# A change to a kernel

A Trainium2 kernel in raw Bass. Each change is traced through the code before it is run; then its result is given, and at the end why.

## The inputs

From the reference program:

~~~python
kernel_name = 'mk_metaformer_d1_conv_nchw384_r2_16ce35'
~~~

The reference program's inputs, by name, type and shape:

~~~text
x: float32 [16, 192, 32, 32]
L0_conv_temperature: float32 [8, 1, 1]
L0_conv_qkv_w: float32 [576, 192]
L0_conv_qkv_b: float32 [576]
L0_conv_proj_w: float32 [192, 192]
L0_conv_proj_b: float32 [192]
L0_ffn_gate_w: float32 [192, 4]
L0_ffn_gate_b: float32 [4]
L0_ffn_w1: float32 [4, 192, 768]
L0_ffn_b1: float32 [4, 768]
L0_ffn_w2: float32 [4, 768, 192]
L0_ffn_b2: float32 [4, 192]
~~~

## The kernel

This version passes the check below. Parts that the changes do not touch are left out, as marked.

~~~python
from contextlib import ExitStack
import concourse.bass as bass
from concourse import mybir
F32 = mybir.dt.float32
F16 = mybir.dt.float16
I32 = mybir.dt.int32
ALU = mybir.AluOpType
ACT = mybir.ActivationFunctionType
AX = mybir.AxisListType
B, C, NTOK = 16, 192, 1024
NH, HD = 8, 24
P = 128
HC = C // 2
NT = NTOK // P
HALF = 512
QKV = 3 * C
QCOLS = QKV // 2
NE, HID = 4, 4 * C
NK = HID // P
WSCALE = 64.0
EXP_RANGE = 60.0
KROWS = 4 * HD + 1
GH = NH // 2
UNITS = NH * NT
PRING = 8
QRING = 2
LN1_EPS, LN2_EPS, NORM_EPS = 1e-6, 1e-5, 1e-12
MAGIC = 1597463007.0
PRODUCTS = [(0, 0, P), (1, 1, P), (2, 2, P), (0, 3, P), (1, 4, 64)]
class Steps:
    def __init__(self, eng, sem, base=0):
        self.eng, self.sem, self.base, self.n = eng, sem, base, 0
    def mark(self, ins):
        ins.then_inc(self.sem, 1)
        self.n += 1
        return self.n
    def wait(self, n):
        self.eng.wait_ge(self.sem, self.base + n)
    def now(self, ins):
        self.wait(self.mark(ins))
def rsqrt(eng, steps, v, y, t):
    steps.now(eng.tensor_scalar(t.bitcast(I32), v.bitcast(I32), 1, None, ALU.logical_shift_right))
    steps.now(eng.tensor_scalar(y.bitcast(I32), t.bitcast(I32), -1.0, MAGIC, ALU.mult, ALU.add))
    for _ in range(3):
        steps.now(eng.scalar_tensor_tensor(t, y, -0.5, y, ALU.mult, ALU.mult))
        steps.now(eng.tensor_tensor(t, t, v, ALU.mult))
        steps.now(eng.scalar_tensor_tensor(y, t, 1.5, y, ALU.add, ALU.mult))
def mean_and_var(eng, steps, stats, mean, var, t, eps):
    steps.mark(eng.tensor_tensor(mean, stats[:, :, 1], stats[:, :, 4], ALU.add))
    steps.mark(eng.tensor_tensor(t, stats[:, :, 1], stats[:, :, 4], ALU.subtract))
    steps.now(eng.tensor_tensor(var, stats[:, :, 2], stats[:, :, 5], ALU.add))
    steps.mark(eng.tensor_scalar(mean, mean, 0.5, 0.0, ALU.mult, ALU.add))
    steps.mark(eng.tensor_scalar(t, t, 0.5, 0.0, ALU.mult, ALU.add))
    steps.now(eng.tensor_scalar(var, var, 1.0 / C, eps, ALU.mult, ALU.add))
    steps.now(eng.tensor_tensor(t, t, t, ALU.mult))
    steps.now(eng.tensor_tensor(var, var, t, ALU.add))
def post_order():
    out = []
    for r in range(NT + 2):
        out += [(k, r - lag) for lag, k in enumerate("abc") if 0 <= r - lag < NT]
    return out
ROUND0, ROUND = 13, 5
POST_SLOTS = [(2, 3, 4), (0, 2), (0, 2), (0, 2), (0, 2), (0, 2), (0, 2), (0, 2), (0, 1)]
def unit_jobs():
    post = iter(post_order())
    jobs = {u: [("x", u)] for u in range(NT)}
    for u in range(NT, ROUND0):
        jobs[u] = [next(post)]
    jobs[ROUND0 - 1].append(("n", 0))
    for r in range(NT + 1):
        u = ROUND0 + ROUND * r
        if r < NT:
            jobs[u] = [("u", r)]
            jobs[u + 1] = [("v", r)]
        if r + 1 < NT:
            jobs[u + 2] = [("n", r + 1)]
        if r > 0:
            jobs[u + 3] = [("q", r - 1)]
            jobs[u + 4] = [("k", r - 1)]
        for v in POST_SLOTS[r]:
            jobs.setdefault(u + v, []).insert(0, next(post))
    assert next(post, None) is None
    return jobs
JOBS = unit_jobs()
NPRE = sum(k not in "abc" for js in JOBS.values() for k, _ in js)
NPOST = sum(k in "abc" for js in JOBS.values() for k, _ in js)
POOL_STEPS = 8 + 2 * NT
PRE_STEPS = 64
POST_STEPS = 8
def job_base(img):
    if isinstance(img, int) and img <= 0:
        return NPRE * (img + 1)
    if isinstance(img, int) and img == B:
        return job_base(B - 1) + NPOST
    return 2 * NPRE + (NPRE + NPOST) * (img - 1)
def has_pre(img):
    return not isinstance(img, int) or img + 1 < B
def has_post(img):
    return not isinstance(img, int) or img >= 1
def jobs_at(img, u):
    return [(k, t) for k, t in JOBS.get(u, []) if (has_post(img) if k in "abc" else has_pre(img))]
def job_index(img, key):
    n = 0
    for u in range(UNITS):
        for j in jobs_at(img, u):
            if j == key:
                return n
            n += 1
    raise KeyError(key)
def attention_phase(nc, ctx, x, temp, qkv_w, qkv_b, proj_w, proj_b, x1_tokens):
    def sb(name, shape, dt=F32):
        return ctx.enter_context(nc.sbuf_tensor(name, shape, dt))
    def sem(name):
        return ctx.enter_context(nc.semaphore(name))
# ... lines 115 to 121 left out
    bias_proj = sb("bias_proj", [P, C])
    temps = sb("temps", [P, NH])
    shift = sb("shift", [P, 2, NH])
    x_in = sb("x_in", [HC, 2, NTOK])
    x_tok = sb("x_tok", [P, NT, C])
    x_res = sb("x_res", [P, 2, NT, C])
    stats = sb("stats", [P, NT, 6])
    mean = sb("mean", [P, NT])
    var = sb("var", [P, NT])
    rstd = sb("rstd", [P, NT])
    tmp8 = sb("tmp8", [P, NT])
    xn = sb("xn", [P, C])
    xn_split = sb("xn_split", [P, 2, 2 * C], F16)
    xn_t = sb("xn_t", [P, 2, 3, P], F16)
    qk = sb("qk", [P, NT, 2 * NH, HD])
    qk_sq = sb("qk_sq", [P, 2 * NH, HD])
    sumsq = sb("sumsq", [P, NT, 2 * NH])
    inv_norm = sb("inv_norm", [P, NT, 2 * NH])
    minus_half = sb("minus_half", [P, 2 * NH])
    head_scale = sb("head_scale", [P, 2 * NH])
    qk_split = sb("qk_split", [P, QRING, 2 * NH, 4, HD], F16)
    v_aug = sb("v_aug", [P, 2, NT, NH, 32])
    stacks = sb("stacks", [KROWS, 2, 2, NH, NTOK], F16)
    probs = sb("probs", [P, PRING, NTOK])
# ... lines 146 to 154 left out
    ps_s = ctx.enter_context(nc.psum_tensor("ps_s", [P, 2, 2, HALF], F32))
    ps_o = ctx.enter_context(nc.psum_tensor("ps_o", [P, 2, HALF], F32))
    ps_m = ctx.enter_context(nc.psum_tensor("ps_m", [P, 2, HALF], F32))
# ... lines 158 to 165 left out
    with nc.Block() as block:
        @block.sync
        def _(sp):
            wv = qkv_w.rearrange("(j r) c -> r j c", r=HC)
            sp.dma_start(w_src[:, :, 0:C], wv).then_inc(s_wload, 16)
            sp.dma_start(w_src[:, :, C:2 * C], wv).then_inc(s_wload, 16)
            sp.dma_start(p_src, proj_w.rearrange("(j r) c -> r j c", r=HC)).then_inc(s_wload, 16)
            sp.dma_start(bias_qkv[:, :], qkv_b.rearrange("(a n) -> a n", a=1).to_broadcast([P, QKV])).then_inc(s_bload, 16)
            sp.dma_start(bias_proj[:, :], proj_b.rearrange("(a n) -> a n", a=1).to_broadcast([P, C])).then_inc(s_bload, 16)
            sp.dma_start(temps[:, :], temp.rearrange("h a b -> (a b) h").to_broadcast([P, NH])).then_inc(s_bload, 16)
        @block.gpsimd
        def _(pool):
            pool.memset(ident[:, :], 0.0).then_inc(s_zero, 1)
            pool.memset(ident16[:, :], 0.0).then_inc(s_zero, 1)
            pool.wait_ge(s_zero, 2)
            for m in (ident, ident16):
                pool.affine_select(out=m[:, :], in_=m[:, :], compare_op=ALU.not_equal, fill=1.0, base=0,
                                   pattern=[[-1, P]], channel_multiplier=1).then_inc(s_const, 1)
            own = Steps(pool, s_const, 2)
            own.now(pool.memset(v_aug[:, :, :, :, HD:HD + 1], 1.0))
            own.now(pool.memset(v_aug[:, :, :, :, HD + 1:32], 0.0))
            for par in range(2):
                own.now(pool.memset(stacks[KROWS - 1:KROWS, par, 0, :, :], 1.0))
            pool.memset(x1[:, 0, 0:1], 0.0).then_inc(s_x1_free, 16)
        @block.tensor
        def _(pe):
            pe.wait_ge(s_const, 1)
            pe.wait_ge(s_wload, 48)
            n = 0
            for s, lo in ((0, 0), (1, P), (2, 64)):
                for j in range(6):
                    if n >= 2:
                        pe.wait_ge(s_wt_free, n - 1)
                    pe.transpose(ps_m[:, n % 2, 0:HC], w_src[:, j, lo:lo + P], ident[0:HC, 0:HC]).then_inc(s_wt, 1)
                    n += 1
            for k in range(2):
                for j in range(2):
                    pe.wait_ge(s_wt_free, n - 1)
                    pe.transpose(ps_m[0:HC, n % 2, 0:HC], p_src[:, j, k * HC:(k + 1) * HC],
                                 ident[0:HC, 0:HC]).then_inc(s_wt, 1)
                    n += 1
        @block.vector
        def _(dve):
            st = Steps(dve, s_setup)
            n = 0
            for s in range(3):
                for j in range(6):
                    dve.wait_ge(s_wt, n + 1)
                    dve.tensor_scalar(w_f32[:, s, j * HC:(j + 1) * HC], ps_m[:, n % 2, 0:HC], WSCALE, None,
                                      ALU.mult).then_inc(s_wt_free, 1)
                    n += 1
            for k in range(2):
                for j in range(2):
                    dve.wait_ge(s_wt, n + 1)
                    dve.tensor_copy(w_proj[:, k, j * HC:(j + 1) * HC],
                                    ps_m[0:HC, n % 2, 0:HC]).then_inc(s_wt_free, 1)
                    n += 1
            dve.wait_ge(s_wt_free, n)
            st.now(dve.tensor_copy(w_qkv[:, 0:3, :], w_f32))
            st.now(dve.tensor_tensor(w_qkv[:, 3, :], w_f32[:, 0, :], w_qkv[:, 0, :], ALU.subtract))
            st.now(dve.tensor_tensor(w_qkv[0:64, 4, :], w_f32[0:64, 1, :], w_qkv[0:64, 1, :], ALU.subtract))
            dve.wait_ge(s_bload, 48)
            st.now(dve.memset(minus_half[:, :], -0.5))
            st.now(dve.memset(head_scale[:, :], 1.0))
            st.now(dve.tensor_copy(head_scale[:, 0:NH], temps[:, :]))
            st.now(dve.tensor_scalar(shift[:, 0, :], temps[:, :], -1.0, None, ALU.mult))
            st.now(dve.tensor_tensor(shift[:, 1, :], shift[:, 0, :], temps[:, :], ALU.max))
            st.now(dve.tensor_scalar(shift[:, 0, :], shift[:, 1, :], -EXP_RANGE, 0.0, ALU.add, ALU.max))
            st.now(dve.tensor_scalar(shift[:, 1, :], shift[:, 0, :], -1.0, None, ALU.mult))
            for par in range(2):
                st.now(dve.tensor_copy(stacks[KROWS - 1:KROWS, par, 1, :, :],
                                       shift[KROWS - 1:KROWS, 1, :].unsqueeze(2).to_broadcast([1, NH, NTOK])))
    s_x = sem("s_x")
    s_job = sem("s_job")
    s_job_done = sem("s_job_done")
    s_xn = sem("s_xn")
    s_qk = sem("s_qk")
    s_scores = sem("s_scores")
    s_probs = sem("s_probs")
    s_pv = sem("s_pv")
    s_o = sem("s_o")
    s_pre = sem("s_pre")
    s_pool = sem("s_pool")
    s_rstd = sem("s_rstd")
    s_sumsq = sem("s_sumsq")
    s_inv = sem("s_inv")
    s_post = sem("s_post")
    def sp_image(sp, img):
        if not isinstance(img, int) or img + 2 < B:
            sp.wait_ge(s_job, job_base(img) + job_index(img, ("x", NT - 1)) + 1)
            nxt = img + 2 if isinstance(img, int) else (img + 2) % B
            sp.dma_start(x_in[:, :, :], x_img[nxt]).then_inc(s_x, 16)
        if has_post(img):
            sp.wait_ge(s_job_done, job_base(img) + job_index(img, ("c", NT - 1)) + 1)
            sp.dma_start(x1_img[img - 1], x1[:, :, :]).then_inc(s_x1_free, 16)
    def scores(pe, img, par, u):
        g, m, j = u // (UNITS // 2), u % (UNITS // 2) // GH, u % GH
        h = g * GH + j
        if u == 0:
            pe.wait_ge(s_job_done, job_base(img))
        if not (isinstance(img, int) and UNITS * img + u < 2):
            pe.wait_ge(s_probs, UNITS * img + (u - 1))
        for f in range(2):
            mm = pe.matmul(ps_s[:, u % 2, f, :], stacks[:, par, 1, h, m * P:(m + 1) * P],
                           stacks[:, par, 0, h, f * HALF:(f + 1) * HALF], start=True, stop=True)
        mm.then_inc(s_scores, 1)
    def pv(pe, img, par, k):
        p, f = k // 2, k % 2
        g, m = p // (UNITS // 4), p % (UNITS // 4) // 2
        if f == 0:
            pe.wait_ge(s_probs, UNITS * img + 2 * p + 2)
        if p % (UNITS // 4) == 0 and not (isinstance(img, int) and img == 0 and g == 0):
            pe.wait_ge(s_o, 4 * img + 2 * g + f - 1)
        for u in (2 * p, 2 * p + 1):
            j = u % GH
            mm = pe.matmul(ps_o[32 * j:32 * j + 32, f, :], v_aug[:, par, m, g * GH + j, :],
                           probs[:, u % PRING, f * HALF:(f + 1) * HALF], start=(m == 0), stop=(m == NT - 1))
        mm.then_inc(s_pv, 1)
    def products(pe, out, slot, cols):
        for i, (c, w, rows) in enumerate(PRODUCTS):
            mm = pe.matmul(out, xn_t[0:rows, slot, c, :], w_qkv[0:rows, w, cols], start=(i == 0), stop=(i == 4))
        return mm
    def pe_job(pe, img, par, base, n, job):
        kind, t = job
        bank = ps_m[:, n % 2, :]
        if not (isinstance(img, int) and img == -1 and n < 2):
            pe.wait_ge(s_job_done, base + n - 1)
        tile = slice(t * P, (t + 1) * P)
        npre = NT * (img + 1)
        if kind == "x":
# ... lines 296 to 303 left out
                mm = pe.transpose(b16[:, k * P:(k + 1) * P], xn_split[:, t % 2, k * P:(k + 1) * P], ident16[:, :])
        elif kind in "uv":
            if kind == "u":
                pe.wait_ge(s_job_done, base + job_index(img, ("n", t)) + 1)
            off = QCOLS * "uv".index(kind)
            mm = products(pe, bank[:, 0:QCOLS], t % 2, slice(off, off + QCOLS))
        elif kind in "qk":
            if kind == "q":
                pe.wait_ge(s_qk, npre + t + 1)
            b16 = bank.bitcast(F16)
            for h in range(NH):
# ... lines 315 to 320 left out
            for g in range(2):
                mm = pe.transpose(bank[:, g * P:(g + 1) * P], o_sb[:, 1 - par, g, tile], ident[:, :])
        elif kind == "b":
            pe.wait_ge(s_job_done, base + job_index(img, ("a", t)) + 1)
            for k in range(2):
                mm = pe.transpose(bank[0:HC, k * P:(k + 1) * P], o_norm[:, t % 2, k * HC:(k + 1) * HC], ident[:, :])
        else:
            pe.wait_ge(s_job_done, base + job_index(img, ("b", t)) + 1)
            for k in range(2):
                mm = pe.matmul(bank[:, 0:C], o_t[:, t % 2, k, :], w_proj[:, k, :], start=(k == 0), stop=(k == 1))
        mm.then_inc(s_job, 1)
    def pe_image(pe, img, par, attend=True):
        base, n = job_base(img), 0
        for u in range(UNITS):
            if attend:
                scores(pe, img, par, u)
            if u >= 3 and attend:
                pv(pe, img, par, u - 3)
            elif u < 3 and has_post(img):
                pv(pe, img - 1, 1 - par, UNITS - 3 + u)
            for job in jobs_at(img, u):
                pe_job(pe, img, par, base, n, job)
                n += 1
    def act_image(act, img):
        for u in range(UNITS):
            act.wait_ge(s_scores, UNITS * img + u + 1)
            if not (isinstance(img, int) and UNITS * img + u < PRING):
                act.wait_ge(s_pv, UNITS * img + 2 * ((u - PRING) // 2) + 2)
            act.activation(probs[:, u % PRING, :], ps_s[:, u % 2, :, :].rearrange("p f n -> p (f n)"),
                           ACT.Exp).then_inc(s_probs, 1)
    def take_o(dve, img, par, g, f):
        dve.wait_ge(s_pv, UNITS * img + UNITS // 2 * (g + 1) - 1 + f)
        dve.tensor_copy(o_sb[:, par, g, f * HALF:(f + 1) * HALF], ps_o[:, f, :]).then_inc(s_o, 1)
    def dve_job(dve, img, par, base, n, job, pre, post):
        kind, t = job
        bank = ps_m[:, n % 2, :]
        dve.wait_ge(s_job, base + n + 1)
        if not (isinstance(img, int) and img == -1 and n == 0):
            dve.wait_ge(s_job_done, base + n)
        nxt = 1 - par
        if kind == "x":
            dve.bn_stats(stats[:, t, :], bank[:, 0:C])
            dve.tensor_copy(x_tok[:, t, :], bank[:, 0:C]).then_inc(s_job_done, 1)
        elif kind == "n":
            dve.tensor_copy(xn_t[:, t % 2, :, :].rearrange("p k n -> p (k n)"),
                            bank.bitcast(F16)[:, 0:3 * P]).then_inc(s_job_done, 1)
            if t + 2 < NT:
                split_rows(dve, img, t + 2, pre)
        elif kind == "u":
            dve.scalar_tensor_tensor(qk[:, t, :, :].rearrange("p h d -> p (h d)")[:, 0:QCOLS], bank[:, 0:QCOLS],
                                     1.0 / WSCALE, bias_qkv[:, 0:QCOLS], ALU.mult, ALU.add).then_inc(s_job_done, 1)
        elif kind == "v":
            dve.scalar_tensor_tensor(v_aug[:, nxt, t, :, 0:HD], bank[:, HC:HC + C].rearrange("p (h d) -> p h d", d=HD),
                                     1.0 / WSCALE, bias_qkv[:, 2 * C:QKV].rearrange("p (h d) -> p h d", d=HD),
                                     ALU.mult, ALU.add)
            dve.scalar_tensor_tensor(qk[:, t, :, :].rearrange("p h d -> p (h d)")[:, QCOLS:2 * C], bank[:, 0:HC],
                                     1.0 / WSCALE, bias_qkv[:, QCOLS:2 * C], ALU.mult, ALU.add).then_inc(s_job_done, 1)
            dve.wait_ge(s_job_done, base + n + 1)
            pre.now(dve.tensor_tensor(qk_sq[:, :, :], qk[:, t, :, :], qk[:, t, :, :], ALU.mult))
            dve.tensor_reduce(sumsq[:, t, :], qk_sq[:, :, :], AX.X, ALU.add).then_inc(s_sumsq, 1)
            dve.wait_ge(s_sumsq, NT * (img + 1) + t + 1)
        elif kind in "qk":
            dve.tensor_copy(stacks[0:4 * HD, nxt, "qk".index(kind), :, t * P:(t + 1) * P],
                            bank.bitcast(F16)[0:4 * HD, :].rearrange("p (h n) -> p h n", h=NH)).then_inc(s_job_done, 1)
        elif kind == "a":
            o = bank[:, 0:2 * P].rearrange("p (h d) -> p h d", d=32)
            post.now(dve.reciprocal(o_rec[:, :], o[:, :, HD]))
            dve.tensor_tensor(o_norm[:, t % 2, :].rearrange("p (h d) -> p h d", d=HD), o[:, :, 0:HD],
                              o_rec[:, :].unsqueeze(2).to_broadcast([P, NH, HD]), ALU.mult).then_inc(s_job_done, 1)
        elif kind == "b":
            dve.tensor_copy(o_t[:, t % 2, :, :].rearrange("p k n -> p (k n)"),
                            bank[0:HC, 0:2 * P]).then_inc(s_job_done, 1)
        else:
            if t == 0:
                dve.wait_ge(s_x1_free, 16 * img)
            dve.tensor_tensor(x1[:, t, :], bank[:, 0:C], x_res[:, nxt, t, :], ALU.add).then_inc(s_job_done, 1)
            if has_pre(img):
                dve.wait_ge(s_job_done, base + n + 1)
                residual(dve, nxt, t, pre)
    def residual(dve, nxt, t, pre):
        pre.now(dve.tensor_tensor(x_res[:, nxt, t, :], x_tok[:, t, :], bias_proj[:, :], ALU.add))
    def split_rows(dve, img, t, pre):
        if t == 0:
            dve.wait_ge(s_rstd, img + 2)
        else:
            dve.wait_ge(s_xn, NT * (img + 1) + t)
        pre.now(dve.tensor_scalar(xn[:, :], x_tok[:, t, :], mean[:, t:t + 1], rstd[:, t:t + 1],
                                  ALU.subtract, ALU.mult))
        pre.now(dve.tensor_copy(xn_split[:, t % 2, 0:C], xn[:, :]))
        dve.tensor_tensor(xn_split[:, t % 2, C:2 * C], xn[:, :], xn_split[:, t % 2, 0:C],
                          ALU.subtract).then_inc(s_xn, 1)
    def split_heads(dve, img, t, pre):
        s = t % QRING
        dve.wait_ge(s_inv, NT * (img + 1) + t + 1)
        pre.now(dve.tensor_tensor(qk[:, t, :, :], qk[:, t, :, :],
                                  inv_norm[:, t, :].unsqueeze(2).to_broadcast([P, 2 * NH, HD]), ALU.mult))
        q, k = qk[:, t, 0:NH, :], qk[:, t, NH:2 * NH, :]
        q2 = q.unsqueeze(2).to_broadcast([P, NH, 2, HD])
        k2 = k.unsqueeze(2).to_broadcast([P, NH, 2, HD])
        qs, ks = qk_split[:, s, 0:NH, :, :], qk_split[:, s, NH:2 * NH, :, :]
        pre.mark(dve.tensor_copy(qs[:, :, 0:4:2, :], q2))
        pre.now(dve.tensor_copy(ks[:, :, 0:2, :], k2))
        pre.mark(dve.tensor_tensor(qs[:, :, 1:4:2, :], q2, qs[:, :, 0:4:2, :], ALU.subtract))
        dve.tensor_tensor(ks[:, :, 2:4, :], k2, ks[:, :, 0:2, :], ALU.subtract).then_inc(s_qk, 1)
    def pool_image(pool, img):
        own = Steps(pool, s_pool, POOL_STEPS * (img + 1))
        pool.wait_ge(s_job_done, job_base(img) + job_index(img, ("x", NT - 1)) + 1)
        mean_and_var(pool, own, stats, mean[:, :], var[:, :], tmp8[:, :], LN1_EPS)
        pool.tensor_tensor(rstd[:, :], var[:, :], minus_half[:, 0:NT], ALU.pow).then_inc(s_rstd, 1)
        for t in range(NT):
            pool.wait_ge(s_sumsq, NT * (img + 1) + t + 1)
            inv = inv_norm[:, t, :]
            own.now(pool.tensor_tensor(inv, sumsq[:, t, :], minus_half[:, :], ALU.pow))
            own.now(pool.tensor_scalar(inv, inv, 1.0 / NORM_EPS, 0.0, ALU.min, ALU.add))
            pool.tensor_tensor(inv, inv, head_scale[:, :], ALU.mult).then_inc(s_inv, 1)
    def dve_image(dve, img, par, attend=True):
        base, n = job_base(img), 0
        pre = Steps(dve, s_pre, PRE_STEPS * (img + 1))
        post = Steps(dve, s_post, POST_STEPS * (img - 1))
        if has_pre(img) and not (isinstance(img, int) and img == -1):
            dve.wait_ge(s_xn, NT * (img + 1))
            dve.wait_ge(s_qk, NT * (img + 1))
        for u in range(UNITS):
            if u in (1, 2) and has_post(img):
                take_o(dve, img - 1, 1 - par, 1, u - 1)
            if u in (33, 34) and attend:
                take_o(dve, img, par, 0, u - 33)
            for job in jobs_at(img, u):
                dve_job(dve, img, par, base, n, job, pre, post)
                n += 1
            if has_pre(img):
                if u == ROUND0 - 2:
                    for t in range(2):
                        split_rows(dve, img, t, pre)
                t, v = divmod(u - ROUND0, ROUND)
                if v == 1 and 1 <= t <= NT:
                    split_heads(dve, img, t - 1, pre)
        if has_pre(img) and not has_post(img):
            for t in range(NT):
                residual(dve, 1 - par, t, pre)
        if has_post(img):
            assert post.n == POST_STEPS, post.n
        if has_pre(img):
            assert pre.n == PRE_STEPS, (pre.n, PRE_STEPS)
    with nc.Block() as block:
        @block.sync
        def _(sp):
            sp.dma_start(x_in[:, :, :], x_img[0]).then_inc(s_x, 16)
            sp_image(sp, -1)
            sp_image(sp, 0)
            with sp.Fori(0, B // 2 - 1) as i:
                for k in range(2):
                    sp_image(sp, i * 2 + 1 + k)
            sp_image(sp, B - 1)
            sp_image(sp, B)
            sp.wait_ge(s_x1_free, 16 * (B + 1))
        @block.tensor
        def _(pe):
            pe_image(pe, -1, 1, attend=False)
            pe_image(pe, 0, 0)
            with pe.Fori(0, B // 2 - 1) as i:
                for k in range(2):
                    pe_image(pe, i * 2 + 1 + k, 1 - k)
            pe_image(pe, B - 1, 1)
            pe_image(pe, B, 0, attend=False)
        @block.scalar
        def _(act):
            act_image(act, 0)
            with act.Fori(0, B // 2 - 1) as i:
                for k in range(2):
                    act_image(act, i * 2 + 1 + k)
            act_image(act, B - 1)
        @block.gpsimd
        def _(pool):
            pool_image(pool, -1)
            pool_image(pool, 0)
            with pool.Fori(0, B // 2 - 1) as i:
                for k in range(2):
                    pool_image(pool, i * 2 + 1 + k)
        @block.vector
        def _(dve):
            dve_image(dve, -1, 1, attend=False)
            dve_image(dve, 0, 0)
            with dve.Fori(0, B // 2 - 1) as i:
                for k in range(2):
                    dve_image(dve, i * 2 + 1 + k, 1 - k)
            dve_image(dve, B - 1, 1)
            dve_image(dve, B, 0, attend=False)
BT = 4
BTOK = BT * P
NBLK = B * NTOK // BTOK
STEPS = NE * NK
LAG = 2
HBUF, HSPLIT = 3, 4
MLP_PRE_STEPS = 59
SPLIT_STEPS = 7
F_AT, N_AT, G_AT = 4, 10, 14
EXP_AT, GATE_AT = 16, 17
def mlp_jobs_at(blk, n):
    post = not isinstance(blk, int) or blk >= 1
    pre = not isinstance(blk, int) or blk + 1 < NBLK
    jobs = []
# ... lines 523 to 535 left out
def mlp_phase(nc, ctx, x1_tokens, gate_w, gate_b, w1, b1, w2, b2, out):
    def sb(name, shape, dt=F32):
        return ctx.enter_context(nc.sbuf_tensor(name, shape, dt))
    def sem(name):
        return ctx.enter_context(nc.semaphore(name))
# ... lines 541 to 556 left out
    stats = sb("m_stats", [P, BT, 6])
    mean = sb("m_mean", [P, BT])
    var = sb("m_var", [P, BT])
# ... lines 560 to 563 left out
    xn_t = sb("m_xn_t", [P, 2, 3, BTOK], F16)
# ... lines 565 to 578 left out
    ps_h = ctx.enter_context(nc.psum_tensor("ps_h", [P, HBUF, BTOK], F32))
    ps_y = ctx.enter_context(nc.psum_tensor("ps_y", [P, 2, 2, 512], F32))
    ps_j = ctx.enter_context(nc.psum_tensor("ps_j", [P, 512], F32))
# ... lines 582 to 587 left out
    with nc.Block() as block:
        @block.sync
        def _(sp):
            for e in range(NE):
                if e >= 2:
                    sp.wait_ge(s_setup, SPLIT_STEPS * (e - 1))
                for s, (lo, hi, at) in enumerate(((0, P, 0), (P, C, 0), (64, C, 0))):
                    sp.dma_start(stage1[at:at + hi - lo, e % 2, s, :], w1[e, lo:hi, :]).then_inc(s_wl[e % 2], 16)
                sp.dma_start(stage1[64:P, e % 2, 1, :], w1[e, 0:64, :]).then_inc(s_wl[e % 2], 16)
                sp.dma_start(stage2[:, e % 2, :, :], w2[e].rearrange("(k p) c -> p k c", p=P)).then_inc(s_wl[e % 2], 16)
        @block.scalar
        def _(act):
            for s, (lo, hi) in enumerate(((0, P), (P, C), (64, C))):
                act.dma_start(stage_g[0:hi - lo, s, :], gate_w[lo:hi, :]).then_inc(s_bl, 16)
            act.dma_start(stage_g[64:P, 1, :], gate_w[0:64, :]).then_inc(s_bl, 16)
            act.dma_start(stage_b[:, :], b1.rearrange("e (k p) -> (e k) p", p=P)).then_inc(s_bl, 16)
            act.dma_start(bias2[:, :, :], b2.rearrange("(a e) c -> a e c", a=1).to_broadcast([P, NE, C])).then_inc(s_bl, 16)
            act.dma_start(bias_g[:, :], gate_b.rearrange("(a e) -> a e", a=1).to_broadcast([P, NE])).then_inc(s_bl, 16)
        @block.gpsimd
        def _(pool):
            pool.memset(ident[:, :], 0.0).then_inc(s_zero, 1)
            pool.memset(ident16[:, :], 0.0).then_inc(s_zero, 1)
            pool.memset(lower[:, :, :], 0.0).then_inc(s_zero, 1)
            pool.wait_ge(s_zero, 3)
            for m in (ident, ident16):
                pool.affine_select(out=m[:, :], in_=m[:, :], compare_op=ALU.not_equal, fill=1.0, base=0,
                                   pattern=[[-1, P]], channel_multiplier=1).then_inc(s_const, 1)
            own = Steps(pool, s_const, 2)
            for i in range(1, NE):
                own.now(pool.memset(lower[:, i, 0:i], 1.0))
            pool.memset(y_out[:, 0, 0:1], 0.0).then_inc(s_out, 16)
        @block.tensor
        def _(pe):
            pe.wait_ge(s_const, 1)
            pe.wait_ge(s_bl, 16 * 7)
            pe.transpose(ps_j[:, 0:NE * NK], stage_b[:, :], ident[0:NE * NK, 0:NE * NK]).then_inc(s_b1, 1)
        @block.vector
        def _(dve):
            st = Steps(dve, s_setup)
            def split(src, parts, lows):
                st.now(dve.tensor_scalar(src, src, WSCALE, None, ALU.mult))
                st.now(dve.tensor_copy(parts, src))
                for a, hi, lo in lows:
                    st.mark(dve.tensor_tensor(lo, a, hi, ALU.subtract))
                st.wait(st.n)
            for e in range(NE):
                dve.wait_ge(s_wl[e % 2], 80 * (e // 2 + 1))
# ... lines 635 to 646 left out
    s_job = sem("m_job")
    s_job_done = sem("m_job_done")
# ... lines 649 to 693 left out
        kind, t = job
# ... lines 695 to 713 left out
    def pe_block(pe, blk, par, main=True):
        base, j = mlp_job_base(blk), 0
# ... lines 716 to 753 left out
        kind, t = job
# ... lines 755 to 806 left out
    def dve_block(dve, blk, par, main=True):
        base, j = mlp_job_base(blk), 0
        has_pre = not isinstance(blk, int) or blk + 1 < NBLK
        has_post = not isinstance(blk, int) or blk >= 1
        nxt = 1 - par
        pre = Steps(dve, s_pre, MLP_PRE_STEPS * (blk + 1))
        own = Steps(dve, s_own, (STEPS + NE * (BT - 1)) * blk)
# ... lines 814 to 856 left out
        def _(sp):
            sp.dma_start(x1_in[:, :, :], x1_blk[0]).then_inc(s_x1, 16)
            sp_block(sp, -1, 0, 0)
            sp_block(sp, 0, 0, 0)
            with sp.Fori(0, NBLK // 2 - 1) as i:
                for k in range(2):
                    sp_block(sp, i * 2 + 1 + k, i, k)
            sp_block(sp, NBLK - 1, B - 1, 0)
            sp_block(sp, NBLK, B - 1, 1)
            sp.wait_ge(s_out, 16 * (NBLK + 1))
        @block.tensor
        def _(pe):
            pe_block(pe, -1, 1, main=False)
            pe_block(pe, 0, 0)
            with pe.Fori(0, NBLK // 2 - 1) as i:
                for k in range(2):
                    pe_block(pe, i * 2 + 1 + k, 1 - k)
            pe_block(pe, NBLK - 1, 1)
            pe_block(pe, NBLK, 0, main=False)
        @block.scalar
        def _(act):
            act_block(act, -1, main=False)
            act_block(act, 0)
            with act.Fori(0, NBLK // 2 - 1) as i:
                for k in range(2):
                    act_block(act, i * 2 + 1 + k)
            act_block(act, NBLK - 1)
        @block.vector
        def _(dve):
            dve_block(dve, -1, 1, main=False)
            dve_block(dve, 0, 0)
            with dve.Fori(0, NBLK // 2 - 1) as i:
                for k in range(2):
                    dve_block(dve, i * 2 + 1 + k, 1 - k)
            dve_block(dve, NBLK - 1, 1)
            dve_block(dve, NBLK, 0, main=False)
_INS = ['x', 'L0_conv_temperature', 'L0_conv_qkv_w', 'L0_conv_qkv_b', 'L0_conv_proj_w', 'L0_conv_proj_b',
        'L0_ffn_gate_w', 'L0_ffn_gate_b', 'L0_ffn_w1', 'L0_ffn_b1', 'L0_ffn_w2', 'L0_ffn_b2']
_OUTS = [((B, C, 32, 32), 'float32')]
def metaformer_block(nc, x, temp, qkv_w, qkv_b, proj_w, proj_b, gate_w, gate_b, w1, b1, w2, b2, out, x1_tokens=None):
    if x1_tokens is None:
        x1_tokens = nc.dram_tensor("x1_tokens", [B * NTOK, C], F32, kind="Internal").ap()
# ... lines 899 to 902 left out
def kernel(**inputs):
# ... lines 904 to 908 left out
    for name in _INS:
        a = _np.ascontiguousarray(inputs[name])
        arrays[f"in_{name}_dram"] = a
        args.append(nc.dram_tensor(f"in_{name}_dram", a.shape, mybir.dt.from_np(a.dtype), kind="ExternalInput").ap())
    for i, (shape, dtype) in enumerate(_OUTS):
        dt = mybir.dt.from_np(_np.dtype(dtype))
        args.append(nc.dram_tensor(f"out_{i}_dram", shape, dt, kind="ExternalOutput").ap())
# ... lines 916 to 919 left out
~~~

## The check

Each version is built for the chip and then run in the instruction-level simulator with its race detector on. The run must end, and the outputs must be finite and agree with the reference within bounds. A version can fail by a data race, a semaphore race, a deadlock, NaN or inf, wrong values, a read of memory that it has not written, or a refusal by the build. The simulator fills memory that was never written with NaN and refuses most reads of bytes that still belong to an earlier tile.

## Change 1, to the kernel above

~~~diff
--- before.py
+++ after.py
@@ -45,7 +45,7 @@
         steps.now(eng.scalar_tensor_tensor(t, y, -0.5, y, ALU.mult, ALU.mult))
         steps.now(eng.tensor_tensor(t, t, v, ALU.mult))
         steps.now(eng.scalar_tensor_tensor(y, t, 1.5, y, ALU.add, ALU.mult))
-def mean_and_var(eng, steps, stats, mean, var, t, eps):
+def mean_and_var(eng, steps, stats, mean, var, t, eps, done=None):
     steps.mark(eng.tensor_tensor(mean, stats[:, :, 1], stats[:, :, 4], ALU.add))
     steps.mark(eng.tensor_tensor(t, stats[:, :, 1], stats[:, :, 4], ALU.subtract))
     steps.now(eng.tensor_tensor(var, stats[:, :, 2], stats[:, :, 5], ALU.add))
@@ -53,60 +53,57 @@
     steps.mark(eng.tensor_scalar(t, t, 0.5, 0.0, ALU.mult, ALU.add))
     steps.now(eng.tensor_scalar(var, var, 1.0 / C, eps, ALU.mult, ALU.add))
     steps.now(eng.tensor_tensor(t, t, t, ALU.mult))
-    steps.now(eng.tensor_tensor(var, var, t, ALU.add))
+    last = eng.tensor_tensor(var, var, t, ALU.add)
+    if done is None:
+        steps.now(last)
+    else:
+        last.then_inc(done, 1)
 def post_order():
     out = []
     for r in range(NT + 2):
         out += [(k, r - lag) for lag, k in enumerate("abc") if 0 <= r - lag < NT]
     return out
 ROUND0, ROUND = 13, 5
-POST_SLOTS = [(2, 3, 4), (0, 2), (0, 2), (0, 2), (0, 2), (0, 2), (0, 2), (0, 2), (0, 1)]
+POST_SLOTS = [(1, 3, 4), (1, 3, 4)] + [(3, 4)] * (NT - 1)
 def unit_jobs():
     post = iter(post_order())
     jobs = {u: [("x", u)] for u in range(NT)}
-    for u in range(NT, ROUND0):
-        jobs[u] = [next(post)]
-    jobs[ROUND0 - 1].append(("n", 0))
-    for r in range(NT + 1):
+    jobs.update({u: [next(post)] for u in range(NT, ROUND0 - 1)})
+    jobs[ROUND0 - 1] = [("n", 0)]
+    for r in range(NT + 2):
         u = ROUND0 + ROUND * r
+        jobs.update({u + v: [] for v in range(ROUND)})
         if r < NT:
-            jobs[u] = [("u", r)]
-            jobs[u + 1] = [("v", r)]
+            jobs[u].append(("u", r))
+            jobs[u + 1].append(("v", r))
+        if r >= 2:
+            jobs[u].append(("q", r - 2))
+            jobs[u + 2].append(("k", r - 2))
         if r + 1 < NT:
-            jobs[u + 2] = [("n", r + 1)]
-        if r > 0:
-            jobs[u + 3] = [("q", r - 1)]
-            jobs[u + 4] = [("k", r - 1)]
-        for v in POST_SLOTS[r]:
-            jobs.setdefault(u + v, []).insert(0, next(post))
-    assert next(post, None) is None
+            jobs[u + 2].append(("n", r + 1))
+        for v in POST_SLOTS[r] if r <= NT else ():
+            jobs[u + v].append(next(post))
+    assert next(post, None) is None and jobs[ROUND0 + ROUND * (NT + 1) + 2][-1] == ("k", NT - 1)
     return jobs
 JOBS = unit_jobs()
-NPRE = sum(k not in "abc" for js in JOBS.values() for k, _ in js)
-NPOST = sum(k in "abc" for js in JOBS.values() for k, _ in js)
-POOL_STEPS = 8 + 2 * NT
-PRE_STEPS = 64
+ON_SCALAR = "qkn"
+POOL_STEPS = 2 * NT
+PRE_STEPS = 63
 POST_STEPS = 8
-def job_base(img):
-    if isinstance(img, int) and img <= 0:
-        return NPRE * (img + 1)
-    if isinstance(img, int) and img == B:
-        return job_base(B - 1) + NPOST
-    return 2 * NPRE + (NPRE + NPOST) * (img - 1)
 def has_pre(img):
     return not isinstance(img, int) or img + 1 < B
 def has_post(img):
     return not isinstance(img, int) or img >= 1
 def jobs_at(img, u):
     return [(k, t) for k, t in JOBS.get(u, []) if (has_post(img) if k in "abc" else has_pre(img))]
-def job_index(img, key):
-    n = 0
-    for u in range(UNITS):
-        for j in jobs_at(img, u):
-            if j == key:
-                return n
-            n += 1
-    raise KeyError(key)
+def jobs_of(img):
+    return [j for u in range(UNITS) for j in jobs_at(img, u)]
+def count(jobs, scalar=None):
+    return sum(scalar is None or (k in ON_SCALAR) == scalar for k, _ in jobs)
+def jobs_before(img, scalar=None):
+    if isinstance(img, int) and img <= 1 or isinstance(img, int) and img == B:
+        return sum(count(jobs_of(i), scalar) for i in range(-1, img))
+    return jobs_before(1, scalar) + count(jobs_of(2), scalar) * (img - 1)
 def attention_phase(nc, ctx, x, temp, qkv_w, qkv_b, proj_w, proj_b, x1_tokens):
     def sb(name, shape, dt=F32):
         return ctx.enter_context(nc.sbuf_tensor(name, shape, dt))
@@ -138,6 +135,7 @@
     sumsq = sb("sumsq", [P, NT, 2 * NH])
     inv_norm = sb("inv_norm", [P, NT, 2 * NH])
     minus_half = sb("minus_half", [P, 2 * NH])
+    least_sq = sb("least_sq", [P, 2 * NH])
     head_scale = sb("head_scale", [P, 2 * NH])
     qk_split = sb("qk_split", [P, QRING, 2 * NH, 4, HD], F16)
     v_aug = sb("v_aug", [P, 2, NT, NH, 32])
@@ -226,6 +224,7 @@
             st.now(dve.tensor_tensor(w_qkv[0:64, 4, :], w_f32[0:64, 1, :], w_qkv[0:64, 1, :], ALU.subtract))
             dve.wait_ge(s_bload, 48)
             st.now(dve.memset(minus_half[:, :], -0.5))
+            st.now(dve.memset(least_sq[:, :], NORM_EPS ** 2))
             st.now(dve.memset(head_scale[:, :], 1.0))
             st.now(dve.tensor_copy(head_scale[:, 0:NH], temps[:, :]))
             st.now(dve.tensor_scalar(shift[:, 0, :], temps[:, :], -1.0, None, ALU.mult))
@@ -238,6 +237,7 @@
     s_x = sem("s_x")
     s_job = sem("s_job")
     s_job_done = sem("s_job_done")
+    s_job_act = sem("s_job_act")
     s_xn = sem("s_xn")
     s_qk = sem("s_qk")
     s_scores = sem("s_scores")
@@ -246,23 +246,32 @@
     s_o = sem("s_o")
     s_pre = sem("s_pre")
     s_pool = sem("s_pool")
+    s_var = sem("s_var")
     s_rstd = sem("s_rstd")
+    s_res = sem("s_res")
     s_sumsq = sem("s_sumsq")
     s_inv = sem("s_inv")
     s_post = sem("s_post")
+    def wait_taken(eng, img, job):
+        n = job if isinstance(job, int) else jobs_of(img).index(job)
+        if n < 0:
+            img, n = img - 1, n + len(jobs_of(img - 1))
+        scalar = jobs_of(img)[n][0] in ON_SCALAR
+        eng.wait_ge(s_job_act if scalar else s_job_done,
+                    jobs_before(img, scalar) + count(jobs_of(img)[:n + 1], scalar))
     def sp_image(sp, img):
         if not isinstance(img, int) or img + 2 < B:
-            sp.wait_ge(s_job, job_base(img) + job_index(img, ("x", NT - 1)) + 1)
+            sp.wait_ge(s_job, jobs_before(img) + jobs_of(img).index(("x", NT - 1)) + 1)
             nxt = img + 2 if isinstance(img, int) else (img + 2) % B
             sp.dma_start(x_in[:, :, :], x_img[nxt]).then_inc(s_x, 16)
         if has_post(img):
-            sp.wait_ge(s_job_done, job_base(img) + job_index(img, ("c", NT - 1)) + 1)
+            wait_taken(sp, img, ("c", NT - 1))
             sp.dma_start(x1_img[img - 1], x1[:, :, :]).then_inc(s_x1_free, 16)
     def scores(pe, img, par, u):
         g, m, j = u // (UNITS // 2), u % (UNITS // 2) // GH, u % GH
         h = g * GH + j
         if u == 0:
-            pe.wait_ge(s_job_done, job_base(img))
+            wait_taken(pe, img, -1)
         if not (isinstance(img, int) and UNITS * img + u < 2):
             pe.wait_ge(s_probs, UNITS * img + (u - 1))
         for f in range(2):
@@ -285,11 +294,11 @@
         for i, (c, w, rows) in enumerate(PRODUCTS):
             mm = pe.matmul(out, xn_t[0:rows, slot, c, :], w_qkv[0:rows, w, cols], start=(i == 0), stop=(i == 4))
         return mm
-    def pe_job(pe, img, par, base, n, job):
+    def pe_job(pe, img, par, n, job):
         kind, t = job
         bank = ps_m[:, n % 2, :]
         if not (isinstance(img, int) and img == -1 and n < 2):
-            pe.wait_ge(s_job_done, base + n - 1)
+            wait_taken(pe, img, n - 2)
         tile = slice(t * P, (t + 1) * P)
         npre = NT * (img + 1)
         if kind == "x":
@@ -304,7 +313,7 @@
                 mm = pe.transpose(b16[:, k * P:(k + 1) * P], xn_split[:, t % 2, k * P:(k + 1) * P], ident16[:, :])
         elif kind in "uv":
             if kind == "u":
-                pe.wait_ge(s_job_done, base + job_index(img, ("n", t)) + 1)
+                wait_taken(pe, img, ("n", t))
             off = QCOLS * "uv".index(kind)
             mm = products(pe, bank[:, 0:QCOLS], t % 2, slice(off, off + QCOLS))
         elif kind in "qk":
@@ -321,16 +330,16 @@
             for g in range(2):
                 mm = pe.transpose(bank[:, g * P:(g + 1) * P], o_sb[:, 1 - par, g, tile], ident[:, :])
         elif kind == "b":
-            pe.wait_ge(s_job_done, base + job_index(img, ("a", t)) + 1)
+            wait_taken(pe, img, ("a", t))
             for k in range(2):
                 mm = pe.transpose(bank[0:HC, k * P:(k + 1) * P], o_norm[:, t % 2, k * HC:(k + 1) * HC], ident[:, :])
         else:
-            pe.wait_ge(s_job_done, base + job_index(img, ("b", t)) + 1)
+            wait_taken(pe, img, ("b", t))
             for k in range(2):
                 mm = pe.matmul(bank[:, 0:C], o_t[:, t % 2, k, :], w_proj[:, k, :], start=(k == 0), stop=(k == 1))
         mm.then_inc(s_job, 1)
     def pe_image(pe, img, par, attend=True):
-        base, n = job_base(img), 0
+        n = 0
         for u in range(UNITS):
             if attend:
                 scores(pe, img, par, u)
@@ -339,33 +348,44 @@
             elif u < 3 and has_post(img):
                 pv(pe, img - 1, 1 - par, UNITS - 3 + u)
             for job in jobs_at(img, u):
-                pe_job(pe, img, par, base, n, job)
+                pe_job(pe, img, par, n, job)
                 n += 1
-    def act_image(act, img):
+    def act_image(act, img, par, attend=True):
+        n = 0
         for u in range(UNITS):
-            act.wait_ge(s_scores, UNITS * img + u + 1)
-            if not (isinstance(img, int) and UNITS * img + u < PRING):
-                act.wait_ge(s_pv, UNITS * img + 2 * ((u - PRING) // 2) + 2)
-            act.activation(probs[:, u % PRING, :], ps_s[:, u % 2, :, :].rearrange("p f n -> p (f n)"),
-                           ACT.Exp).then_inc(s_probs, 1)
+            if attend:
+                act.wait_ge(s_scores, UNITS * img + u + 1)
+                if not (isinstance(img, int) and UNITS * img + u < PRING):
+                    act.wait_ge(s_pv, UNITS * img + 2 * ((u - PRING) // 2) + 2)
+                act.activation(probs[:, u % PRING, :], ps_s[:, u % 2, :, :].rearrange("p f n -> p (f n)"),
+                               ACT.Exp).then_inc(s_probs, 1)
+            for kind, t in jobs_at(img, u):
+                if kind in ON_SCALAR:
+                    act.wait_ge(s_job, jobs_before(img) + n + 1)
+                if kind == "n":
+                    act.activation(xn_t[:, t % 2, :, :].rearrange("p k n -> p (k n)"),
+                                   ps_m[:, n % 2, :].bitcast(F16)[:, 0:3 * P], ACT.Copy).then_inc(s_job_act, 1)
+                elif kind in "qk":
+                    act.activation(stacks[0:4 * HD, 1 - par, "qk".index(kind), :, t * P:(t + 1) * P],
+                                   ps_m[:, n % 2, :].bitcast(F16)[0:4 * HD, :].rearrange("p (h n) -> p h n", h=NH),
+                                   ACT.Copy).then_inc(s_job_act, 1)
+                n += 1
     def take_o(dve, img, par, g, f):
         dve.wait_ge(s_pv, UNITS * img + UNITS // 2 * (g + 1) - 1 + f)
         dve.tensor_copy(o_sb[:, par, g, f * HALF:(f + 1) * HALF], ps_o[:, f, :]).then_inc(s_o, 1)
-    def dve_job(dve, img, par, base, n, job, pre, post):
+    def dve_job(dve, img, par, n, job, pre, post):
         kind, t = job
+        done = jobs_before(img, False) + count(jobs_of(img)[:n], False)
         bank = ps_m[:, n % 2, :]
-        dve.wait_ge(s_job, base + n + 1)
+        dve.wait_ge(s_job, jobs_before(img) + n + 1)
         if not (isinstance(img, int) and img == -1 and n == 0):
-            dve.wait_ge(s_job_done, base + n)
+            dve.wait_ge(s_job_done, done)
         nxt = 1 - par
         if kind == "x":
+            if t == 0 and not (isinstance(img, int) and img == -1):
+                dve.wait_ge(s_res, img + 1)
             dve.bn_stats(stats[:, t, :], bank[:, 0:C])
             dve.tensor_copy(x_tok[:, t, :], bank[:, 0:C]).then_inc(s_job_done, 1)
-        elif kind == "n":
-            dve.tensor_copy(xn_t[:, t % 2, :, :].rearrange("p k n -> p (k n)"),
-                            bank.bitcast(F16)[:, 0:3 * P]).then_inc(s_job_done, 1)
-            if t + 2 < NT:
-                split_rows(dve, img, t + 2, pre)
         elif kind == "u":
             dve.scalar_tensor_tensor(qk[:, t, :, :].rearrange("p h d -> p (h d)")[:, 0:QCOLS], bank[:, 0:QCOLS],
                                      1.0 / WSCALE, bias_qkv[:, 0:QCOLS], ALU.mult, ALU.add).then_inc(s_job_done, 1)
@@ -375,13 +395,6 @@
                                      ALU.mult, ALU.add)
             dve.scalar_tensor_tensor(qk[:, t, :, :].rearrange("p h d -> p (h d)")[:, QCOLS:2 * C], bank[:, 0:HC],
                                      1.0 / WSCALE, bias_qkv[:, QCOLS:2 * C], ALU.mult, ALU.add).then_inc(s_job_done, 1)
-            dve.wait_ge(s_job_done, base + n + 1)
-            pre.now(dve.tensor_tensor(qk_sq[:, :, :], qk[:, t, :, :], qk[:, t, :, :], ALU.mult))
-            dve.tensor_reduce(sumsq[:, t, :], qk_sq[:, :, :], AX.X, ALU.add).then_inc(s_sumsq, 1)
-            dve.wait_ge(s_sumsq, NT * (img + 1) + t + 1)
-        elif kind in "qk":
-            dve.tensor_copy(stacks[0:4 * HD, nxt, "qk".index(kind), :, t * P:(t + 1) * P],
-                            bank.bitcast(F16)[0:4 * HD, :].rearrange("p (h n) -> p h n", h=NH)).then_inc(s_job_done, 1)
         elif kind == "a":
             o = bank[:, 0:2 * P].rearrange("p (h d) -> p h d", d=32)
             post.now(dve.reciprocal(o_rec[:, :], o[:, :, HD]))
@@ -394,47 +407,57 @@
             if t == 0:
                 dve.wait_ge(s_x1_free, 16 * img)
             dve.tensor_tensor(x1[:, t, :], bank[:, 0:C], x_res[:, nxt, t, :], ALU.add).then_inc(s_job_done, 1)
-            if has_pre(img):
-                dve.wait_ge(s_job_done, base + n + 1)
-                residual(dve, nxt, t, pre)
-    def residual(dve, nxt, t, pre):
-        pre.now(dve.tensor_tensor(x_res[:, nxt, t, :], x_tok[:, t, :], bias_proj[:, :], ALU.add))
     def split_rows(dve, img, t, pre):
         if t == 0:
             dve.wait_ge(s_rstd, img + 2)
         else:
             dve.wait_ge(s_xn, NT * (img + 1) + t)
+        if t >= 2:
+            wait_taken(dve, img, ("n", t - 2))
         pre.now(dve.tensor_scalar(xn[:, :], x_tok[:, t, :], mean[:, t:t + 1], rstd[:, t:t + 1],
                                   ALU.subtract, ALU.mult))
         pre.now(dve.tensor_copy(xn_split[:, t % 2, 0:C], xn[:, :]))
         dve.tensor_tensor(xn_split[:, t % 2, C:2 * C], xn[:, :], xn_split[:, t % 2, 0:C],
                           ALU.subtract).then_inc(s_xn, 1)
-    def split_heads(dve, img, t, pre):
-        s = t % QRING
-        dve.wait_ge(s_inv, NT * (img + 1) + t + 1)
-        pre.now(dve.tensor_tensor(qk[:, t, :, :], qk[:, t, :, :],
-                                  inv_norm[:, t, :].unsqueeze(2).to_broadcast([P, 2 * NH, HD]), ALU.mult))
-        q, k = qk[:, t, 0:NH, :], qk[:, t, NH:2 * NH, :]
-        q2 = q.unsqueeze(2).to_broadcast([P, NH, 2, HD])
-        k2 = k.unsqueeze(2).to_broadcast([P, NH, 2, HD])
-        qs, ks = qk_split[:, s, 0:NH, :, :], qk_split[:, s, NH:2 * NH, :, :]
-        pre.mark(dve.tensor_copy(qs[:, :, 0:4:2, :], q2))
-        pre.now(dve.tensor_copy(ks[:, :, 0:2, :], k2))
-        pre.mark(dve.tensor_tensor(qs[:, :, 1:4:2, :], q2, qs[:, :, 0:4:2, :], ALU.subtract))
-        dve.tensor_tensor(ks[:, :, 2:4, :], k2, ks[:, :, 0:2, :], ALU.subtract).then_inc(s_qk, 1)
-    def pool_image(pool, img):
+    def head_norms(dve, img, t, pre):
+        wait_taken(dve, img, ("v", t))
+        if not (isinstance(img, int) and img == -1 and t == 0):
+            dve.wait_ge(s_sumsq, NT * (img + 1) + t)
+        pre.now(dve.tensor_tensor(qk_sq[:, :, :], qk[:, t, :, :], qk[:, t, :, :], ALU.mult))
+        dve.tensor_reduce(sumsq[:, t, :], qk_sq[:, :, :], AX.X, ALU.add).then_inc(s_sumsq, 1)
+    def split_heads(dve, img, t, pre, part):
+        q2, k2 = (qk[:, t, NH * i:NH * (i + 1), :].unsqueeze(2).to_broadcast([P, NH, 2, HD]) for i in range(2))
+        qs, ks = (qk_split[:, t % QRING, NH * i:NH * (i + 1), :, :] for i in range(2))
+        if part == 0:
+            dve.wait_ge(s_inv, NT * (img + 1) + t + 1)
+            pre.now(dve.tensor_tensor(qk[:, t, :, :], qk[:, t, :, :],
+                                      inv_norm[:, t, :].unsqueeze(2).to_broadcast([P, 2 * NH, HD]), ALU.mult))
+        elif part == 1:
+            if t >= QRING:
+                wait_taken(dve, img, ("k", t - QRING))
+            pre.mark(dve.tensor_copy(qs[:, :, 0:4:2, :], q2))
+            pre.now(dve.tensor_copy(ks[:, :, 0:2, :], k2))
+            pre.mark(dve.tensor_tensor(qs[:, :, 1:4:2, :], q2, qs[:, :, 0:4:2, :], ALU.subtract))
+        else:
+            dve.tensor_tensor(ks[:, :, 2:4, :], k2, ks[:, :, 0:2, :], ALU.subtract).then_inc(s_qk, 1)
+    def pool_image(pool, img, par):
         own = Steps(pool, s_pool, POOL_STEPS * (img + 1))
-        pool.wait_ge(s_job_done, job_base(img) + job_index(img, ("x", NT - 1)) + 1)
-        mean_and_var(pool, own, stats, mean[:, :], var[:, :], tmp8[:, :], LN1_EPS)
+        pool.wait_ge(s_var, img + 2)
         pool.tensor_tensor(rstd[:, :], var[:, :], minus_half[:, 0:NT], ALU.pow).then_inc(s_rstd, 1)
         for t in range(NT):
             pool.wait_ge(s_sumsq, NT * (img + 1) + t + 1)
             inv = inv_norm[:, t, :]
-            own.now(pool.tensor_tensor(inv, sumsq[:, t, :], minus_half[:, :], ALU.pow))
-            own.now(pool.tensor_scalar(inv, inv, 1.0 / NORM_EPS, 0.0, ALU.min, ALU.add))
+            own.now(pool.tensor_tensor(inv, sumsq[:, t, :], least_sq[:, :], ALU.max))
+            own.now(pool.tensor_tensor(inv, inv, minus_half[:, :], ALU.pow))
             pool.tensor_tensor(inv, inv, head_scale[:, :], ALU.mult).then_inc(s_inv, 1)
+        if has_post(img):
+            wait_taken(pool, img, ("c", NT - 1))
+        else:
+            wait_taken(pool, img, ("x", NT - 1))
+        pool.tensor_tensor(x_res[:, 1 - par, :, :], x_tok[:, :, :],
+                           bias_proj[:, :].unsqueeze(1).to_broadcast([P, NT, C]), ALU.add).then_inc(s_res, 1)
     def dve_image(dve, img, par, attend=True):
-        base, n = job_base(img), 0
+        n = 0
         pre = Steps(dve, s_pre, PRE_STEPS * (img + 1))
         post = Steps(dve, s_post, POST_STEPS * (img - 1))
         if has_pre(img) and not (isinstance(img, int) and img == -1):
@@ -446,18 +469,23 @@
             if u in (33, 34) and attend:
                 take_o(dve, img, par, 0, u - 33)
             for job in jobs_at(img, u):
-                dve_job(dve, img, par, base, n, job, pre, post)
+                if job[0] not in ON_SCALAR:
+                    dve_job(dve, img, par, n, job, pre, post)
                 n += 1
             if has_pre(img):
+                if u == NT:
+                    wait_taken(dve, img, ("x", NT - 1))
+                    mean_and_var(dve, pre, stats, mean[:, :], var[:, :], tmp8[:, :], LN1_EPS, s_var)
                 if u == ROUND0 - 2:
                     for t in range(2):
                         split_rows(dve, img, t, pre)
-                t, v = divmod(u - ROUND0, ROUND)
-                if v == 1 and 1 <= t <= NT:
-                    split_heads(dve, img, t - 1, pre)
-        if has_pre(img) and not has_post(img):
-            for t in range(NT):
-                residual(dve, 1 - par, t, pre)
+                r, v = divmod(u - ROUND0, ROUND)
+                if v == 1 and 0 <= r < NT:
+                    head_norms(dve, img, r, pre)
+                if v == 2 and 0 <= r and r + 2 < NT:
+                    split_rows(dve, img, r + 2, pre)
+                if v in (0, 3, 4) and 0 < r <= NT:
+                    split_heads(dve, img, r - 1, pre, (0, 3, 4).index(v))
         if has_post(img):
             assert post.n == POST_STEPS, post.n
         if has_pre(img):
@@ -485,18 +513,19 @@
             pe_image(pe, B, 0, attend=False)
         @block.scalar
         def _(act):
-            act_image(act, 0)
+            act_image(act, -1, 1, attend=False)
+            act_image(act, 0, 0)
             with act.Fori(0, B // 2 - 1) as i:
                 for k in range(2):
-                    act_image(act, i * 2 + 1 + k)
-            act_image(act, B - 1)
+                    act_image(act, i * 2 + 1 + k, 1 - k)
+            act_image(act, B - 1, 1)
         @block.gpsimd
         def _(pool):
-            pool_image(pool, -1)
-            pool_image(pool, 0)
+            pool_image(pool, -1, 1)
+            pool_image(pool, 0, 0)
             with pool.Fori(0, B // 2 - 1) as i:
                 for k in range(2):
-                    pool_image(pool, i * 2 + 1 + k)
+                    pool_image(pool, i * 2 + 1 + k, 1 - k)
         @block.vector
         def _(dve):
             dve_image(dve, -1, 1, attend=False)
~~~

### Trace

1. Hunks, in order.
   - `mean_and_var` gains `done`; its last op can increment that semaphore without a wait.
   - `POST_SLOTS` and `unit_jobs` reorder the jobs: q and k run two rounds late, at v 0 and 2.
   - `ON_SCALAR`, `POOL_STEPS` 16 and `PRE_STEPS` 63 are set; `jobs_of`, `count`, `jobs_before` replace `job_base` and `job_index`.
   - New buffer `least_sq`; new semaphores `s_job_act`, `s_var`, `s_res`; new `wait_taken`.
   - `pe_job` uses `wait_taken` for its `ps_m` bank and its operands.
   - `act_image` takes jobs n, q, k from `ps_m` into `xn_t` and `stacks`.
   - `dve_job` loses n, q, k, the square sums and `residual`; x0 waits on `s_res`.
   - `split_rows`, `head_norms` and three-part `split_heads` are called from `dve_image`; mean and variance move to Vector.
   - `pool_image` clamps with `least_sq` and makes `x_res` in one op.

2. Does the schedule hold every job? Units 8 to 11 give 4 post jobs, rounds 0 and 1 give 3 each, rounds 2 to 8 give 2 each: 4+6+14 = 24. Round 9 starts at 13+45 = 58; q7 sits at 58 and k7 at 60, under 64 units. Both asserts in `unit_jobs` hold.

3. Do the step constants agree? `mean_and_var` with `done` marks 7; `split_rows` 2 x 8 = 16; `head_norms` 8; `split_heads` (1+3) x 8 = 32. The sum is 63. Pool makes 2 x 8 = 16, and the reciprocals make 8. All match.

4. Are the counts of `wait_taken` right over image borders? A full image has 48 pre and 24 post jobs, both even, so `n % 2` stays in step. For the symbolic image 1, n = -1 is looked up in a full list although image 0 has no post jobs. The tail of the full list is q7, k7, the same as image 0's tail. The formula gives the count before image 1 minus the jobs after the entry, thus the right number. Image 15 looks in `jobs_of(14)`, a full list; image 16 looks in `jobs_of(15)`, post only, with base `jobs_before(15)`. These agree with the explicit sum used for B.

5. Can PE overwrite a bank still being read? Job n waits for job n-2, which has the same bank and exactly one reader engine. ACT reads n, q, k only after `s_job` reaches its index. PE completes matmuls in program order, so no bank has two live users. The ACT reads take 1024 fp16 values, one 2 KiB bank, and write SBUF; ScalarE may read any dtype from PSUM.

6. Is `scores` of the next image safe waiting only for k7 on `s_job_act`? k7 on ACT follows PE's k7, which follows q7's wait `s_qk`. That count is raised by Vector after v7 was waited for in `head_norms`. So `stacks` and `v_aug` are ordered before scores and pv. ACT's write of `stacks[.., 1 - par, ..]` follows PE jobs issued after the previous image's scores, which closes the overwrite side.

7. Ring reuse. `xn_split` slot t%2 is rewritten after `wait_taken(dve, img, ("n", t - 2))`; for t 0 and 1 the x jobs of this image, waited by `s_job`, come after the old reads. `qk_split` has the same guard on k t-2, and likewise the x jobs for t below 2. `xn_t` t is written after PE's n t, which follows u and v of t-2. A middle trip, t = 4: `split_rows` 4 at unit 25 waits for n2, produced at unit 20, so no cycle. q4 sits at unit 43 and its `split_heads` ends at unit 42.

8. Mean and variance. `s_var` reaches 1 for image -1, and Pool waits `img + 2` = 1. Vector reads `rstd` after `s_rstd`, and the next write of `var` comes later than that wait. `stats` are complete after `wait_taken(dve, img, ("x", NT - 1))`. `mean` is halved under a mark that a later `now` covers. `least_sq` is filled in the setup block before Pool's use. `sumsq` and `inv_norm` are handed over by `s_sumsq` and `s_inv`, and `qk_sq` is reused only after `s_sumsq`.

9. The moved residual. Pool writes `x_res[:, 1 - par, :, :]` from `x_tok` with `.then_inc(s_res, 1)`. Its read of `x_tok` in image -1 follows x7. In a later image it follows c7, the last reader of the same half, and `s_var`'s chain covers x7. The next overwrite of `x_tok` waits: `if t == 0 and not (... img == -1): dve.wait_ge(s_res, img + 1)`. Image 0 waits 1, image 1 waits 2, image 14 waits 15.

10. Which wait orders Vector's read in job c, `x_res[:, nxt, t, :]`, after Pool's write? Rows made by `pool_image(img)` are read in image img+2. The x0 wait of image img+1 needs `s_res` at img+2, which is exactly that write. First trip: `pool_image(-1)` is read in image 1 and covered by image 0's wait for 1. Middle: `pool_image(6)` is read in image 8 and covered by image 7's wait for 8. Near the end: `pool_image(13)` is read in image 15 and covered by image 14's wait for 15.

11. Last trip. `pool_image(14)` runs with par 0 and writes `x_res[:, 1]`, bringing `s_res` to 16. The reader is image 16, `dve_image(dve, B, 0, attend=False)`, with nxt = 1: the same half. The covering wait would be x0 of image 15, but `has_pre(15)` is 16 < 16, false, so image 15 has no x job. Image 16 has none either. No printed line waits for `s_res` at 16.

12. Could another chain order them? The write is Pool's last instruction in this block and raises only `s_res`. The last `s_inv` comes from before it. `wait_taken(pool, img, ("c", NT - 1))` makes Pool follow Vector, not the reverse. c0 in image 16 waits for `s_job`, `s_job_done` and `s_x1_free`, none raised by Pool after the write. The left-out lines of `pe_job` belong to x, n, q, k and a on PE; PE's products there do not include `x_res`. Before the change, Vector made `x_res` itself and waited with `pre.now`; that wait left with `residual`.

13. Is there a hang or a build fault first? Pool's wait for c7 depends on PE and Vector work of the same image only, and x0 of the following image waits for that Pool step, so no cycle arises. The new Pool operands all lie in SBUF, and `least_sq` adds 64 bytes per partition. Left-out lines of `pe_job` are not guessed at.

14. Weighing. The one finding is Pool's last `x_res` write against Vector's c jobs of image 16, unordered on every schedule. A whole image lies between them in time, so values would likely be right, but the race detector goes by ordering. The forecast is a data race.

Verdict before the run: it fails with a data race (chance of passing: 7 in 100).

### Result

The version was refused by the build.

~~~text
AssertionError: tensor_tensor on nc.gpsimd: max with in0 dt.float32, in1 dt.float32 and out dt.float32 has no Pool-engine datapath: with a floating-point out the Pool engine runs only pow, or add, subtract and mult on floating-point inputs (neuron-cc: NCC_IBIR766 "the Pool engine only supports pow/add/subtract/mult for float TensorTensor", or NCC_IXCG966 / NCC_IXCG083 when in0 is a 32- or 64-bit integer); use nc.vector.tensor_tensor
  line 929, in metaformer_block: attention_phase(nc, ctx, x, temp, qkv_w, qkv_b, proj_w, proj_b, x1_tokens)
  line 522, in attention_phase: @block.gpsimd
  line 524, in _: pool_image(pool, -1, 1)
  line 450, in pool_image: own.now(pool.tensor_tensor(inv, sumsq[:, t, :], least_sq[:, :], ALU.max))
~~~

## Trying a fix

The build refuses `own.now(pool.tensor_tensor(inv, sumsq[:, t, :], least_sq[:, :], ALU.max))`: with float32 operands, a Pool `tensor_tensor` runs only pow, add, subtract and mult. Change 1 set this off by clamping the sums with `least_sq` before `ALU.pow`, where the former code clamped afterwards with a `tensor_scalar` and `ALU.min`. The repair needs two Pool steps of supported forms, since `POOL_STEPS` is 16; the former pair is proven, and `least_sq` then has no user. The other printed Pool `tensor_tensor` calls use pow, mult or add.

The refusal also hid the fault of steps 10 to 12: image 16 reads `x_res` with no wait for `s_res` at 16. `pool_image(img - 2)` brings `s_res` to `img`, so job c0 must wait for `img`; there the wait precedes every read.

~~~diff
--- before.py
+++ after.py
@@ -136,5 +136,4 @@
     inv_norm = sb("inv_norm", [P, NT, 2 * NH])
     minus_half = sb("minus_half", [P, 2 * NH])
-    least_sq = sb("least_sq", [P, 2 * NH])
     head_scale = sb("head_scale", [P, 2 * NH])
     qk_split = sb("qk_split", [P, QRING, 2 * NH, 4, HD], F16)
@@ -225,5 +224,4 @@
             dve.wait_ge(s_bload, 48)
             st.now(dve.memset(minus_half[:, :], -0.5))
-            st.now(dve.memset(least_sq[:, :], NORM_EPS ** 2))
             st.now(dve.memset(head_scale[:, :], 1.0))
             st.now(dve.tensor_copy(head_scale[:, 0:NH], temps[:, :]))
@@ -407,4 +405,5 @@
             if t == 0:
                 dve.wait_ge(s_x1_free, 16 * img)
+                dve.wait_ge(s_res, img)
             dve.tensor_tensor(x1[:, t, :], bank[:, 0:C], x_res[:, nxt, t, :], ALU.add).then_inc(s_job_done, 1)
     def split_rows(dve, img, t, pre):
@@ -448,6 +447,6 @@
             pool.wait_ge(s_sumsq, NT * (img + 1) + t + 1)
             inv = inv_norm[:, t, :]
-            own.now(pool.tensor_tensor(inv, sumsq[:, t, :], least_sq[:, :], ALU.max))
-            own.now(pool.tensor_tensor(inv, inv, minus_half[:, :], ALU.pow))
+            own.now(pool.tensor_tensor(inv, sumsq[:, t, :], minus_half[:, :], ALU.pow))
+            own.now(pool.tensor_scalar(inv, inv, 1.0 / NORM_EPS, 0.0, ALU.min, ALU.add))
             pool.tensor_tensor(inv, inv, head_scale[:, :], ALU.mult).then_inc(s_inv, 1)
         if has_post(img):
~~~

Both restored Pool operations were accepted in the passing kernel, and they keep two `own` steps per row. The new wait covers the `x_res` write for image 16; earlier images have already waited for the same count at x0 of the preceding image. No cycle arises, because `pool_image(14)` depends only on work up to c7 of image 14. The remaining risk is another ordering fault in the rearranged jobs, or one that rests on left-out lines. Chance of passing: 85 in 100.

The patched version passed the check.

The run confirms that the build accepts the patched version and that its run ends with right values and no race reported; it was not run on a chip. The patch cures the refusal. It gives up `least_sq` and the clamp before the power. The message's own hint names another place to mend: the `max` on `nc.vector`. The `s_res` wait was not tested alone, so its need is not proven by a run.

## Why change 1 failed

The rule comes from the message: with a floating-point out, the Pool engine accepts a `tensor_tensor` only with the four operations that the message lists. Before the change, the lines were safe because the clamp followed the power as a `tensor_scalar` with an immediate, a different instruction form.

The residual falls under a second rule, taken from the code and not shown by a run: a read on Vector of what Pool wrote must be ordered after Pool's write, for example by a wait for the semaphore that the write raises or through a chain of waits that starts from it. Before the change, Vector made those rows itself.

On a chip. The build refuses this version, so no program exists and nothing reaches a chip.

The trace in hindsight. Step 13 fell short at "The new Pool operands all lie in SBUF". Those words are true, but the step checked memory and size only and did not test the pair of instruction and operation, so it missed the build fault that it asked about. Printed code gave a warning: in the kernel before the change, every printed Pool `tensor_tensor` used add, subtract, mult or pow, and the clamp was a `tensor_scalar`. Step 1 had noted "clamps with `least_sq`", but no step examined the operation.

Steps 11 and 12 name a second fault, the unordered read in image 16. The refusal came first, so no run showed this race. The recount supports it, and the patched version closes it with the wait at c0. For images 1 to 15 that wait adds no order, since x0 of the preceding image has waited for the same count. Step 14 called the race the one finding, which was false: the refused operation was another, and a build refusal precedes any simulation.

Step 5 gives 1024 fp16 values for the ACT reads; that holds for jobs q and k, but job n reads 384, which is harmless. Step 9 overlooked image 0, where `has_post(0)` is false and Pool waits for x7 instead of c7; this is harmless, since no earlier c job has read that half. Step 13 also said that Pool's wait for c7 depends on PE and Vector work of the same image only, but PE also waits there for Scalar, through `s_job_act` and `s_probs`. The counts in steps 2, 3 and 7 recount correctly.

To carry over. When a change rewrites an instruction on `nc.gpsimd`, check the ALU operation against that instruction form and dtype, as well as where its operands lie. By this message, a floating-point Pool `tensor_tensor` has no `max`.
